# Handshake between GpSimd and VectorE over the paired layernorm statistics of the first pass

A Trainium2 kernel in raw Bass, reviewed for correctness before it was run.

## The reference

~~~python
import numpy as np
import jax
import jax.numpy as jnp
def _softmax(x, axis=-1):
    return jax.nn.softmax(x, axis=axis)
def _gelu(x):
    return jax.nn.gelu(x, approximate=True)
def _silu(x):
    return jax.nn.silu(x)
def _sigmoid(x):
    return jax.nn.sigmoid(x)
def _layernorm(x, axis=-1, eps=1e-05):
    m = jnp.mean(x, axis=axis, keepdims=True)
    v = jnp.var(x, axis=axis, keepdims=True)
    return (x - m) / jnp.sqrt(v + eps)
def _scatter_add(tgt, idx, src, axis=0):
    return tgt.at[idx].add(src)
def _segment_sum(src, seg, n):
    return jax.ops.segment_sum(src, seg, n)
kernel_name = 'mk_flamingo_gated_d2_seqx_r4_d2bd43'
def setup_inputs(seed: int=0):
    np.random.seed(seed)
    _w = jnp.asarray
    def _rec_inputs():
        import jax
        import jax.numpy as jnp
        _rk = jax.random.key(seed)
        x = -0.0002928 + 1 * jax.random.normal(jax.random.fold_in(_rk, 1), (128, 128, 256), jnp.float32)
        _lenS = 128 - jax.random.randint(jax.random.fold_in(_rk, 7), (128,), 0, max(1, 128 // 4) + 1, jnp.int32)
        _lenS2 = 128 - jax.random.randint(jax.random.fold_in(_rk, 8), (128,), 0, max(1, 128 // 4) + 1, jnp.int32)
        _ctx_1024P = jax.random.normal(jax.random.fold_in(_rk, 11), (128, 16, 256), jnp.float32)
        _ctx_1024c = jax.random.dirichlet(jax.random.fold_in(_rk, 511), 0.3 * jnp.ones((16,), jnp.float32), (128, 128))
        _ctx_1024t = jnp.einsum('bsk,bkd->bsd', _ctx_1024c, _ctx_1024P)
        _ctx_1024t = _ctx_1024t * jax.lax.rsqrt(jnp.mean(jnp.square(_ctx_1024t)) + 1e-12) * 0.953939
        ctx_1024 = -1.39393e-06 + 0.999914 * (_ctx_1024t + 0.3 * jax.random.normal(jax.random.fold_in(_rk, 611), (128, 128, 256), jnp.float32))
        _validS = jnp.arange(128)[None, :] < _lenS[:, None]
        _validS2 = jnp.arange(128)[None, :] < _lenS2[:, None]
        _causal = jnp.tril(jnp.ones((128, 128), dtype=bool))
        mask_BxSxS2_ik1 = jnp.where(jnp.broadcast_to(_validS2[:, None, :], (128, 128, 128)), 1, 0).astype(jnp.int32)
        _g = jax.random.normal(jax.random.fold_in(_rk, 9001), (2, 2), jnp.float32)
        _g = jnp.sign(_g) * jnp.maximum(jnp.abs(_g), 1.0) + (_g == 0) * 1.0
        g_xattn = _g[0]
        g_ffn = _g[1]
        return (x, ctx_1024, mask_BxSxS2_ik1, g_xattn, g_ffn)
    x, ctx_1024, mask_BxSxS2_ik1, g_xattn, g_ffn = _rec_inputs()
    def _L0_xattn_setup():
        import jax, jax.numpy as jnp
        import numpy as np
        HEADS = 16
        key = jax.random.key(seed)
        k1, k2, k3 = jax.random.split(key, 3)
        B, S, D = (2, 512, 256)
        return {'query': jax.random.normal(k1, (B, S, D), dtype=jnp.float32), 'key': jax.random.normal(k2, (B, S, D), dtype=jnp.float32), 'value': jax.random.normal(k3, (B, S, D), dtype=jnp.float32)}
    _L0_xattn_all = _L0_xattn_setup()
    _L0_xattn_in = {k: v for k, v in _L0_xattn_all.items() if k in ()}
    del _L0_xattn_all
    def _L0_ffn_setup():
        import jax, jax.numpy as jnp
        import numpy as np
        FEATURES = 256
        D_IN = 256
        def fp8_gemm_optimized(x, input_scale, kernel, kernel_scale):
            s_in = input_scale[0]
            s_k = kernel_scale[0]
            x_q = (x.astype(jnp.float32) / s_in).astype(jnp.float8_e4m3fn)
            k_q = (kernel.astype(jnp.float32) / s_k).astype(jnp.float8_e4m3fn)
            y = jnp.dot(x_q.astype(jnp.float32), k_q.astype(jnp.float32), preferred_element_type=jnp.float32)
            return y * (s_in * s_k)
        key = jax.random.key(seed)
        kx, kk, kb = jax.random.split(key, 3)
        x = jax.random.normal(kx, (4, 2048, D_IN), dtype=jnp.float32)
        limit = np.sqrt(6.0 / (D_IN + FEATURES)).astype(np.float32)
        kernel = jax.random.uniform(kk, (D_IN, FEATURES), dtype=jnp.float32, minval=-limit, maxval=limit).astype(jnp.bfloat16)
        input_scale = jnp.ones((1,), dtype=jnp.float32)
        kernel_scale = jnp.ones((1,), dtype=jnp.float32)
        bias = jnp.zeros((FEATURES,), dtype=jnp.bfloat16)
        return {'x': x, 'kernel': kernel, 'input_scale': input_scale, 'kernel_scale': kernel_scale, 'bias': bias}
    _L0_ffn_all = _L0_ffn_setup()
    _L0_ffn_in = {k: v for k, v in _L0_ffn_all.items() if k in ('kernel', 'input_scale', 'kernel_scale', 'bias')}
    del _L0_ffn_all
    def _L1_xattn_setup():
        import jax, jax.numpy as jnp
        import numpy as np
        INPUT_DIM = 256
        HEADS = 16
        D_K = INPUT_DIM // HEADS
        B, S = (4, 512)
        key = jax.random.key(seed)
        ks = jax.random.split(key, 12)
        scale = 1.0 / np.sqrt(INPUT_DIM)
        inp = {'q': jax.random.normal(ks[0], (B, S, INPUT_DIM), jnp.float32), 'k': jax.random.normal(ks[1], (B, S, INPUT_DIM), jnp.float32), 'v': jax.random.normal(ks[2], (B, S, INPUT_DIM), jnp.float32), 'mask': jax.random.randint(ks[3], (B, S, S), 0, 2, jnp.int32), 'Wq': jax.random.normal(ks[4], (INPUT_DIM, INPUT_DIM), jnp.float32) * scale, 'bq': jnp.zeros((INPUT_DIM,), jnp.float32), 'Wk': jax.random.normal(ks[5], (INPUT_DIM, INPUT_DIM), jnp.float32) * scale, 'bk': jnp.zeros((INPUT_DIM,), jnp.float32), 'Wv': jax.random.normal(ks[6], (INPUT_DIM, INPUT_DIM), jnp.float32) * scale, 'bv': jnp.zeros((INPUT_DIM,), jnp.float32), 'Wo': jax.random.normal(ks[7], (INPUT_DIM, INPUT_DIM), jnp.float32) * scale, 'bo': jnp.zeros((INPUT_DIM,), jnp.float32)}
        return inp
    _L1_xattn_all = _L1_xattn_setup()
    _L1_xattn_in = {k: v for k, v in _L1_xattn_all.items() if k in ('Wq', 'bq', 'Wk', 'bk', 'Wv', 'bv', 'Wo', 'bo')}
    del _L1_xattn_all
    def _L1_ffn_setup():
        import jax, jax.numpy as jnp
        import numpy as np
        EPS = 1e-05
        THRESHOLD = 0.7
        QMAX = 127.0
        def _fake_quant_act(x):
            scale = jnp.maximum(jnp.max(jnp.abs(x)), 1e-08) / QMAX
            q = jnp.round(jnp.clip(x / scale, -QMAX, QMAX)) * scale
            return x + jax.lax.stop_gradient(q - x)
        def _ternary_quant_weight(w):
            absw = jnp.abs(w)
            delta = THRESHOLD * jnp.mean(absw)
            mask = (absw > delta).astype(w.dtype)
            alpha = jnp.sum(absw * mask) / jnp.maximum(jnp.sum(mask), 1.0)
            wq = alpha * jnp.sign(w) * mask
            return w + jax.lax.stop_gradient(wq - w)
        key = jax.random.key(seed)
        k1, k2 = jax.random.split(key)
        B, S, D_IN, D_OUT = (4, 2048, 256, 256)
        x = jax.random.normal(k1, (B, S, D_IN), dtype=jnp.float32)
        weight = jax.random.normal(k2, (D_OUT, D_IN), dtype=jnp.float32) * np.sqrt(2.0 / D_IN)
        gamma = jnp.ones((D_IN,), dtype=jnp.float32)
        beta = jnp.zeros((D_IN,), dtype=jnp.float32)
        return {'x': x, 'weight': weight, 'gamma': gamma, 'beta': beta}
    _L1_ffn_all = _L1_ffn_setup()
    _L1_ffn_in = {k: v for k, v in _L1_ffn_all.items() if k in ('weight', 'gamma', 'beta')}
    del _L1_ffn_all
    return {'x': x, 'ctx_1024': ctx_1024, 'mask_BxSxS2_ik1': mask_BxSxS2_ik1, 'g_xattn': g_xattn, 'g_ffn': g_ffn, 'L0_ffn_kernel': _L0_ffn_in['kernel'], 'L0_ffn_input_scale': _L0_ffn_in['input_scale'], 'L0_ffn_kernel_scale': _L0_ffn_in['kernel_scale'], 'L0_ffn_bias': _L0_ffn_in['bias'], 'L1_xattn_Wq': _L1_xattn_in['Wq'], 'L1_xattn_bq': _L1_xattn_in['bq'], 'L1_xattn_Wk': _L1_xattn_in['Wk'], 'L1_xattn_bk': _L1_xattn_in['bk'], 'L1_xattn_Wv': _L1_xattn_in['Wv'], 'L1_xattn_bv': _L1_xattn_in['bv'], 'L1_xattn_Wo': _L1_xattn_in['Wo'], 'L1_xattn_bo': _L1_xattn_in['bo'], 'L1_ffn_weight': _L1_ffn_in['weight'], 'L1_ffn_gamma': _L1_ffn_in['gamma'], 'L1_ffn_beta': _L1_ffn_in['beta']}
def reference(x, ctx_1024, mask_BxSxS2_ik1, g_xattn, g_ffn, L0_ffn_kernel, L0_ffn_input_scale, L0_ffn_kernel_scale, L0_ffn_bias, L1_xattn_Wq, L1_xattn_bq, L1_xattn_Wk, L1_xattn_bk, L1_xattn_Wv, L1_xattn_bv, L1_xattn_Wo, L1_xattn_bo, L1_ffn_weight, L1_ffn_gamma, L1_ffn_beta):
    import jax
    import jax.numpy as jnp
    def _L0_xattn_ref(query, key, value):
        import jax, jax.numpy as jnp
        import numpy as np
        HEADS = 16
        B, S, D = query.shape
        H = HEADS
        dh = D // H
        q = query.reshape(B, S, H, dh)
        k = key.reshape(B, S, H, dh)
        v = value.reshape(B, S, H, dh)
        scale = 1.0 / jnp.sqrt(jnp.asarray(dh, dtype=query.dtype))
        scores = jnp.einsum('bqhd,bkhd->bhqk', q, k) * scale
        probs = jax.nn.softmax(scores, axis=-1)
        out = jnp.einsum('bhqk,bkhd->bqhd', probs, v)
        return out.reshape(B, S, D)
    def _L0_ffn_ref(x, kernel, input_scale, kernel_scale, bias):
        import jax, jax.numpy as jnp
        import numpy as np
        FEATURES = 256
        D_IN = 256
        def fp8_gemm_optimized(x, input_scale, kernel, kernel_scale):
            s_in = input_scale[0]
            s_k = kernel_scale[0]
            x_q = (x.astype(jnp.float32) / s_in).astype(jnp.float8_e4m3fn)
            k_q = (kernel.astype(jnp.float32) / s_k).astype(jnp.float8_e4m3fn)
            y = jnp.dot(x_q.astype(jnp.float32), k_q.astype(jnp.float32), preferred_element_type=jnp.float32)
            return y * (s_in * s_k)
        dtype = jnp.bfloat16
        x = x.astype(dtype)
        orig_shape = x.shape
        x2 = x.reshape(-1, x.shape[-1])
        y = fp8_gemm_optimized(x2, input_scale, kernel, kernel_scale)
        y = y.astype(dtype) + bias
        return y.reshape(orig_shape[:-1] + (FEATURES,))
    def _L1_xattn_ref(q, k, v, mask, Wq, bq, Wk, bk, Wv, bv, Wo, bo):
        import jax, jax.numpy as jnp
        import numpy as np
        INPUT_DIM = 256
        HEADS = 16
        D_K = INPUT_DIM // HEADS
        B, S = (4, 512)
        bs = q.shape[0]
        def proj(x, W, b):
            return (x @ W.T + b).reshape(bs, -1, HEADS, D_K).transpose(0, 2, 1, 3)
        qh, kh, vh = (proj(q, Wq, bq), proj(k, Wk, bk), proj(v, Wv, bv))
        scores = jnp.einsum('bhqd,bhkd->bhqk', qh, kh) / jnp.sqrt(jnp.float32(D_K))
        scores = jnp.where(mask[:, None] == 0, jnp.float32(-1000000000.0), scores)
        attn = jax.nn.softmax(scores, axis=-1)
        ctx = jnp.einsum('bhqk,bhkd->bhqd', attn, vh)
        concat = ctx.transpose(0, 2, 1, 3).reshape(bs, -1, INPUT_DIM)
        return concat @ Wo.T + bo
    def _L1_ffn_ref(x, weight, gamma, beta):
        import jax, jax.numpy as jnp
        import numpy as np
        EPS = 1e-05
        THRESHOLD = 0.7
        QMAX = 127.0
        def _fake_quant_act(x):
            scale = jnp.maximum(jnp.max(jnp.abs(x)), 1e-08) / QMAX
            q = jnp.round(jnp.clip(x / scale, -QMAX, QMAX)) * scale
            return x + jax.lax.stop_gradient(q - x)
        def _ternary_quant_weight(w):
            absw = jnp.abs(w)
            delta = THRESHOLD * jnp.mean(absw)
            mask = (absw > delta).astype(w.dtype)
            alpha = jnp.sum(absw * mask) / jnp.maximum(jnp.sum(mask), 1.0)
            wq = alpha * jnp.sign(w) * mask
            return w + jax.lax.stop_gradient(wq - w)
        mu = jnp.mean(x, axis=-1, keepdims=True)
        var = jnp.mean(jnp.square(x - mu), axis=-1, keepdims=True)
        xn = (x - mu) * jax.lax.rsqrt(var + EPS) * gamma + beta
        xq = _fake_quant_act(xn)
        wq = _ternary_quant_weight(weight)
        return jnp.einsum('bsi,oi->bso', xq, wq)
    x = x + jnp.tanh(g_xattn[0]) * _L0_xattn_ref(_layernorm(x, axis=-1), ctx_1024, ctx_1024)
    x = x + jnp.tanh(g_ffn[0]) * _L0_ffn_ref(_layernorm(x, axis=-1), L0_ffn_kernel, L0_ffn_input_scale, L0_ffn_kernel_scale, L0_ffn_bias)
    x = x + jnp.tanh(g_xattn[1]) * _L1_xattn_ref(_layernorm(x, axis=-1), ctx_1024, ctx_1024, mask_BxSxS2_ik1, L1_xattn_Wq, L1_xattn_bq, L1_xattn_Wk, L1_xattn_bk, L1_xattn_Wv, L1_xattn_bv, L1_xattn_Wo, L1_xattn_bo)
    x = x + jnp.tanh(g_ffn[1]) * _L1_ffn_ref(_layernorm(x, axis=-1), L1_ffn_weight, L1_ffn_gamma, L1_ffn_beta)
    return x
_drawn_inputs = setup_inputs
def setup_inputs(seed=0):
    import zlib
    import numpy as np
    out = dict(_drawn_inputs(seed))
    spreads = {'g_ffn': (-1.0, 0.2),
     'L0_ffn_bias': (0.0, 0.1),
     'L1_xattn_bq': (0.0, 0.515),
     'L1_xattn_bk': (0.0, 0.8),
     'L1_xattn_bv': (0.0, 0.1),
     'L1_xattn_bo': (0.0, 0.1),
     'L1_ffn_gamma': (1.0, 0.2),
     'L1_ffn_beta': (0.0, 0.1)}
    factors = {}
    for name, (base, spread) in spreads.items():
        noise = np.random.default_rng([zlib.crc32(name.encode()), seed]).standard_normal(out[name].shape)
        drawn = base * np.exp(spread * noise) if base else spread * noise
        out[name] = jnp.asarray(drawn.astype(out[name].dtype))
    for name, factor in factors.items():
        out[name] = (out[name] * factor).astype(out[name].dtype)
    return out
~~~

## The kernel before

This version failed with a data race:

~~~text
RaceCondition: Single-core race (core 0)
WRITE(a_stat) without proper synchronization with prior op READ(a_stat) which is Pool instruction #20, but this WRITE is only synchronized with Pool instructions through #9.
Prior Instruction I-680 :  PL TensorTensor out=[dt.float32@a_var_set:[[4, 128], [1, 4]]] in=[dt.float32@a_stat_set+1:[[16, 128], [2, 4]], dt.float32@eps_col_set:[[2, 128], [0, 4]]] op=AluOpType.add  update:S[pool_own]++1
Current Instruction I-3329 : DVE BNStatsAggregate wait:S[vec_own]>=1 out=[dt.float32@a_stat_set+4:[[16, 128], [1, 2]]] in=[dt.float32@st6_set:[[6, 128], [1, 6]]]  update:S[vec_own]++1
~~~

Parts that the change does not touch are left out, as marked.

~~~python
from contextlib import ExitStack
import concourse.bass as bass
from concourse import mybir
FP32 = mybir.dt.float32
BF16 = mybir.dt.bfloat16
I32 = mybir.dt.int32
U32 = mybir.dt.uint32
ALU = mybir.AluOpType
ACT = mybir.ActivationFunctionType
AX = mybir.AxisListType
P = 128
D = 256
H = 16
DH = D // H
G = 4
HG = H // G
DC = D // P
BLK = P // DH
SHIFT_ROW = 7 * DH
VW = DH + 1
RING = 4
UNROLL = 2 * RING
EPS = 1e-5
SCALE = float(DH) ** -0.5
MASKED = -float(2 ** 32)
ROUND = 1.5 * 2.0 ** 23
# ... lines 27 to 31 left out
EXPONENT = 0x7F800000
QMAX = 127.0
THRESHOLD = 0.7
def build(nc, x, ctx, mask, g_xattn, g_ffn, f8_kernel, in_scale, kernel_scale, f8_bias,
          wq, bq, wk, bk, wv, bv, wo, bo, w_tern, gamma, beta, out):
    NB = x.shape[0]
# ... lines 38 to 44 left out
    with stack:
        def sb(name, shape, dt):
            return stack.enter_context(nc.sbuf_tensor(name, shape, dt))
        def ps(name, shape, dt):
            return stack.enter_context(nc.psum_tensor(name, shape, dt))
        def sem(name):
            return stack.enter_context(nc.semaphore(name))
        X = sb("X", [P, NB * D], FP32)
# ... lines 53 to 73 left out
        QK = [sb(f"QK{n}", [P, G, 2, HG * DH], FP32) for n in range(RING)]
# ... lines 75 to 77 left out
        V = [sb(f"V{n}", [P, H, VW], FP32) for n in range(RING)]
        probs = [sb(f"probs{n}", [P, HG, P], FP32) for n in range(2)]
        U = [t[:, :, :, :].rearrange("p g w n -> p (g w n)").rearrange("p (c t) -> p c t", c=4) for t in QK]
        UM = [parts[n // 2][:, n % 2 * 16:n % 2 * 16 + 16, :, :].rearrange("p a b d -> p (a b d)").bitcast(FP32)
# ... lines 82 to 100 left out
        shift = sb("shift", [P, 2 * H], BF16)
        shift_T = sb("shift_T", [2 * H, P], BF16)
        rden = sb("rden", [P, H], FP32)
        attn = sb("attn", [P, D], FP32)
        ff_xy = sb("ff_xy", [P, 2, D], BF16)
        ff_t = sb("ff_t", [P, D], FP32)
        ff_e = sb("ff_e", [P, D], FP32)
        a_y = ff_t[:, :].bitcast(BF16).rearrange("p (b n) -> p b n", b=2)
        ff_qq = sb("ff_qq", [P, 2, D], BF16)
        ff_q = [ff_qq[:, n, :] for n in range(2)]
        ff_qT2 = sb("ff_qT2", [P, 2 * DC, P], BF16)
        ff_qT = ff_qT2[:, 0:DC, :]
        heads_eo = sb("heads_eo", [P, 2], FP32)
        a_stat = sb("a_stat", [P, 2, 4, 2], FP32)
        a_rstd = sb("a_rstd", [P, 2, 4], FP32)
        a_shift = sb("a_shift", [P, 2, 4], FP32)
        a_var = sb("a_var", [P, 4], FP32)
        zero_col = sb("zero_col", [P, 1], FP32)
        xn = ff_xy[:, :, :].rearrange("p c n -> p (c n)").bitcast(FP32)
        ctx_t = [QK[2][:, :, :, :].rearrange("p g w n -> p (g w n)")[:, n * D:(n + 1) * D] for n in range(2)]
        in_T = QK[3][:, :, :, :].rearrange("p g w n -> p g (w n)")
        attn_nT = in_T[:, 0:DC, :]
        c_x = [t[:, :, :, :].rearrange("p g w n -> p (g w n)")[:, 0:D] for t in QK]
        c_q = [t[:, :, :, :].rearrange("p g w n -> p (g w n)")[:, D:2 * D] for t in QK]
        mask_t = [ff_q[n].bitcast(I32) for n in range(2)]
        mask_z = zeros[:, 0:P]
        mask_b = [f8_w[:, n // 2, n % 2 * P:(n % 2 + 1) * P] for n in range(RING)]
        mask_T = [f8_bias_bc[:, n * P:(n + 1) * P] for n in range(2)]
        mask_s = [sb(f"mask_s{n}", [P, 3], FP32) for n in range(RING)]
        max_pair = ps("bank_max", [P, 2, HG, P], FP32)
        exp_pair = ps("bank_exp", [P, 2, HG, P], FP32)
        bank_max = [max_pair[:, n, :, :] for n in range(2)]
        bank_exp = [exp_pair[:, n, :, :] for n in range(2)]
        bank_t = [ps(f"bank_t{n}", [P, 512], FP32) for n in range(2)]
        bank_o = ps("bank_o", [P, 512], FP32)
        bank_m = ps("bank_m", [P, 512], FP32)
        bank_tb = [b[:, :].bitcast(BF16) for b in bank_t]
        bank_mb = bank_m[:, :].bitcast(BF16)
        bank_xb = [b.rearrange("p h t -> p (h t)").bitcast(BF16) for b in bank_max]
        scratch = stk[0][:, :, :, :].rearrange("p w h t -> p (w h t)").bitcast(FP32)
        ones = stk[1][:, :, :, :].rearrange("p w h t -> p (w h t)").bitcast(FP32)[:, 0:P]
        block = stack.enter_context(nc.Block())
        consts_in = sem("consts_in")
        weights_in = sem("weights_in")
        ident_made = sem("ident_made")
        gates_made = sem("gates_made")
        set_w_T = sem("set_w_T")
        set_w_out = sem("set_w_out")
        tern_sum = sem("tern_sum")
        tern_tot = sem("tern_tot")
        tern_made = sem("tern_made")
        setup_done = sem("setup_done")
        pass_ends = [sem(f"pass_end{n}") for n in range(3)]
        pool_own = sem("pool_own")
        vec_own = sem("vec_own")
        x_in = [sem(f"x_in{n}") for n in range(UNROLL)]
        ctx_in = [sem(f"ctx_in{n}") for n in range(RING)]
        mask_in = [sem(f"mask_in{n}") for n in range(2)]
        stats_made = sem("stats_made")
        rstd_made = sem("rstd_made")
        xn_made = sem("xn_made")
        high_made = sem("high_made")
        rest_made = sem("rest_made")
        mid_made = sem("mid_made")
        low_made = sem("low_made")
        v_made = sem("v_made")
        parts_made = sem("parts_made")
        stack_T = sem("stack_T")
        stack_out = sem("stack_out")
        max_scores = sem("max_scores")
        max_read = sem("max_read")
        shift_made = sem("shift_made")
        shift_Td = sem("shift_Td")
        shift_out = sem("shift_out")
        shift_in = sem("shift_in")
        scores = sem("scores")
        probs_made = sem("probs_made")
        attn_made = sem("attn_made")
        attn_out = sem("attn_out")
        attn_back = sem("attn_back")
        attn_read = sem("attn_read")
        fstats_made = sem("fstats_made")
        frstd_made = sem("frstd_made")
        grid_made = sem("grid_made")
        norm_made = sem("norm_made")
        fx_made = sem("fx_made")
        m_made = sem("m_made")
        y_out = sem("y_out")
        attn_x = sem("attn_x")
        x_added = sem("x_added")
        fq_made = sem("fq_made")
        fq_T = sem("fq_T")
        fq_out = sem("fq_out")
        fy_made = sem("fy_made")
        slot_used = sem("slot_used")
        ctx_used = sem("ctx_used")
        mask_used = sem("mask_used")
        in_Td = sem("in_Td")
        in_out = sem("in_out")
        qk_made = sem("qk_made")
        v_proj = sem("v_proj")
        qkv_read = sem("qkv_read")
        last_T = sem("last_T")
        last_out = sem("last_out")
        qk_biased = sem("qk_biased")
        mask_Td = sem("mask_Td")
        mask_out = sem("mask_out")
        cn_made = sem("cn_made")
        cn_T = sem("cn_T")
        cn_out = sem("cn_out")
        y_made = sem("y_made")
        y_read = sem("y_read")
        last_normed = sem("last_normed")
        last_scaled = sem("last_scaled")
        c_centred = sem("c_centred")
        c_scaled = sem("c_scaled")
        c_levels = sem("c_levels")
        scale_in = sem("scale_in")
        scale_all = sem("scale_all")
        x_done = sem("x_done")
        stored = [sem(f"stored{n}") for n in range(RING)]
        def head(n, which, h):
            return stk[n][:, which, h, :]
        def part(n, b, which=None):
            if which is None:
                return parts[n][:, :, b, :]
            v = parts[n][:, :, :, :].rearrange("p (g w h) b d -> p g w h b d", g=G, w=2)
            return v[:, :, which, :, b, :]
        def two(n, which, b):
            v = parts[n][:, :, :, :].rearrange("p (g w h) b d -> p g w h (b d)", g=G, w=2)
            return v[:, :, which, :, b * DH:(b + 2) * DH]
        def steps(run, lo, hi, first, last, engine, close=lambda: None):
            def outside(i):
                run(i, i % RING, lambda off: 0 <= i + off < NB)
                close()
            for i in range(lo, first):
                outside(i)
            with engine.Fori(first, last - UNROLL + 1, UNROLL) as i:
                for k in range(UNROLL):
                    run(i + k, (first + k) % RING, lambda off: True)
                close()
            for i in range(last, hi):
                outside(i)
        def steps_a(run, engine, close=lambda: None):
            def outside(i):
                run(i, i % UNROLL, lambda off: 0 <= i + off < NB)
                close()
            for i in range(A_LO, A_FIRST):
                outside(i)
            with engine.Fori(A_FIRST, A_LAST - UNROLL + 1, UNROLL) as i:
                for k in range(UNROLL):
                    run(i + k, (A_FIRST + k) % UNROLL, lambda off: True)
                close()
            for i in range(A_LAST, A_HI):
                outside(i)
        A_LO, A_HI, A_FIRST, A_LAST = -7, NB + 7, 8, 8 + (NB - 16) // UNROLL * UNROLL
        B_LO, B_HI, B_FIRST, B_LAST = -4, NB + 4, 4, 4 + (NB - 8) // UNROLL * UNROLL
        def xs(b):
            if isinstance(b, int):
                return X[:, b * D:(b + 1) * D]
            return X[:, bass.ds(b * D, D)]
        def xs2(b):
            if isinstance(b, int):
                return X[:, b * D:(b + 2) * D]
            return X[:, bass.ds(b * D, 2 * D)]
        def at(t, b):
            return t[:, b, :] if isinstance(b, int) else t[:, bass.ds(b, 1), :].rearrange("p o n -> p (o n)")
        def col(t, b, w=1):
            return t[:, b:b + 1] if isinstance(b, int) else t[:, bass.ds(b, 1)]
        @block.sync
        def _(sp):
# ... lines 272 to 304 left out
                        sp.wait_ge(ctx_used, 1)
                        sp.sem_inc(ctx_used, -1)
                    s = k % 2
                    sp.dma_start(ctx_t[s], at(ctx_d, i + 4)).then_inc(ctx_in[s], 16)
                    if live(2):
                        sp.wait_ge(mask_used, 1)
                        sp.sem_inc(mask_used, -1)
                    sp.dma_start(mask_t[k % 2], at(mask_d, i + 4)).then_inc(mask_in[k % 2], 16)
                if live(0):
                    sp.wait_ge(shift_out, 1)
                    sp.sem_inc(shift_out, -1)
                    sp.dma_start(stk[k % 2][SHIFT_ROW:SHIFT_ROW + 2, 0, :, :], shift_T[:, :]).then_inc(shift_in, 16)
            steps(step_b, B_LO, B_HI, B_FIRST, B_LAST, sp)
            sp.drain().then_inc(pass_ends[1], 1)
            sp.wait_ge(pass_ends[1], 5)
            def step_c(i, k, live):
                sp.wait_ge(x_done, 1)
                sp.sem_inc(x_done, -1)
                sp.dma_start(at(out_d, i), xs(i)).then_inc(stored[k], 16)
            with sp.Fori(0, NB - UNROLL + 1, UNROLL) as i:
                for k in range(UNROLL):
                    step_c(i + k, k % RING, None)
            for k in range(RING):
                sp.wait_ge(stored[k], 16 * (NB // RING))
        @block.gpsimd
        def _(pool):
            own = [0]
            def mine(ins):
                own[0] += 1
                ins.then_inc(pool_own, 1)
            def settle():
                pool.wait_ge(pool_own, own[0])
            def hand_back():
                mine(pool.drain())
                pool.wait_ge(pool_own, own[0])
                pool.sem_inc(pool_own, -own[0])
                own[0] = 0
            mine(nc.gpsimd.memset(ident[:, :], 0.0))
            mine(nc.gpsimd.memset(identf[:, :], 0.0))
            settle()
            for m in (ident, identf):
                nc.gpsimd.affine_select(out=m[:, :], in_=m[:, :], compare_op=ALU.not_equal, fill=1.0, base=0,
                                        pattern=[[-1, P]], channel_multiplier=1).then_inc(ident_made, 1)
            mine(nc.gpsimd.memset(eps_col[:, 0:1], EPS))
            mine(nc.gpsimd.memset(eps_col[:, 1:2], -0.5))
            mine(nc.gpsimd.memset(zeros[:, :], 0.0))
            mine(nc.gpsimd.memset(zero_col[:, :], 0.0))
            mine(nc.gpsimd.memset(sh, 0.0))
            mine(nc.gpsimd.memset(ones_b, 1.0))
            for v in V:
                mine(nc.gpsimd.memset(v[:, :, :], 1.0))
            settle()
            def inverse_root(dst, tmp, var):
                mine(nc.gpsimd.tensor_tensor(tmp, var, eps_col[:, 0:1], ALU.add))
                settle()
                return nc.gpsimd.tensor_tensor(dst, tmp, eps_col[:, 1:2], ALU.pow)
            def split_parts(k2, k4):
                pool.wait_ge(high_made, 1)
                pool.sem_inc(high_made, -1)
                nc.gpsimd.tensor_tensor(rest[:, :].rearrange("p (h d) -> p h d", d=DH),
                                        QK[k4][:, :, :, :].rearrange("p g w (h d) -> p (g w h) d", d=DH),
                                        part(k2, 0), ALU.subtract).then_inc(rest_made, 1)
            def split_low(k2):
                pool.wait_ge(mid_made, 1)
                pool.sem_inc(mid_made, -1)
                nc.gpsimd.tensor_tensor(part(k2, 2), rest[:, :].rearrange("p (h d) -> p h d", d=DH),
                                        part(k2, 1), ALU.subtract).then_inc(low_made, 1)
            def step_a(i, k, live):
                odd = k % 2 == 1
                if not odd and live(-6):
                    pool.wait_ge(grid_made, 1)
                    pool.sem_inc(grid_made, -1)
                    mine(nc.gpsimd.tensor_tensor(a_t, a_t, a_e, ALU.add))
                    settle()
                    nc.gpsimd.tensor_tensor(ff_qq[:, :, :].rearrange("p b n -> p (b n)"), a_t, a_e, ALU.subtract)\
                      .then_inc(fq_made, 1)
                if odd and (live(3) or live(-5)):
                    s = k // 2 % 2
                    pool.wait_ge(stats_made, 1)
                    pool.sem_inc(stats_made, -1)
                    mine(nc.gpsimd.tensor_tensor(a_var[:, :], a_stat[:, s, :, 1],
                                                 eps_col[:, 0:1].broadcast_to([P, 4]), ALU.add))
                    mine(nc.gpsimd.tensor_tensor(a_shift[:, s, :], zero_col[:, 0:1].broadcast_to([P, 4]),
                                                 a_stat[:, s, :, 0], ALU.subtract))
                    settle()
                    mine(nc.gpsimd.tensor_tensor(a_rstd[:, s, :], a_var[:, :],
                                                 eps_col[:, 1:2].broadcast_to([P, 4]), ALU.pow))
                    settle()
                    nc.gpsimd.tensor_tensor(a_shift[:, s, :], a_shift[:, s, :], a_rstd[:, s, :], ALU.mult)\
                      .then_inc(norm_made, 1)
                if live(1):
                    s = (k + 1) % RING
                    pool.wait_ge(in_out, 1)
                    pool.sem_inc(in_out, -1)
                    mine(nc.gpsimd.tensor_scalar(UM[s][:, :, 0, :], U[s], heads_eo[:, 0:1], 0.0, ALU.mult, ALU.add))
                    nc.gpsimd.tensor_scalar(UM[s][:, :, 1, :], U[s], heads_eo[:, 1:2], 0.0, ALU.mult, ALU.add)\
                      .then_inc(m_made, 1)
                    v_ins = nc.gpsimd.tensor_scalar(V[s][:, :, 0:DH], a_ctx[s].rearrange("p (h d) -> p h d", d=DH),
                                                    gate[:, 0:1], 0.0, ALU.mult, ALU.add)
                    if live(5):
                        mine(v_ins)
                        settle()
                        pool.sem_inc(v_made, 1)
                        pool.sem_inc(slot_used, 1)
                    else:
                        v_ins.then_inc(v_made, 1)
                if live(-3):
                    pool.wait_ge(attn_x, 1)
                    pool.sem_inc(attn_x, -1)
                    pool.sem_inc(attn_read, 1)
                    nc.gpsimd.tensor_tensor(xs(i - 3), xs(i - 3), attn[:, :], ALU.add).then_inc(x_added, 1)
            hand_back()
            steps_a(step_a, pool, hand_back)
            pool.drain().then_inc(pass_ends[0], 1)
            pool.wait_ge(pass_ends[0], 5)
            def step_b(i, k, live):
                if live(-3):
                    pool.wait_ge(fstats_made, 1)
                    pool.sem_inc(fstats_made, -1)
                    s = (k + 1) % 2
                    inverse_root(rstd_f[s][:, 0:1], rstd_f[s][:, 1:2], stat_f[s][:, 1:2]).then_inc(frstd_made, 1)
                if live(3):
                    pool.wait_ge(stats_made, 1)
                    pool.sem_inc(stats_made, -1)
                    s = (k + 3) % RING
                    inverse_root(rstd[s][:, 0:1], rstd[s][:, 1:2], stat[s][:, 1:2]).then_inc(rstd_made, 1)
                if live(-4):
                    pool.wait_ge(last_normed, 1)
                    pool.sem_inc(last_normed, -1)
                    mine(nc.gpsimd.tensor_tensor(ff_t[:, :], ff_t[:, :], gamma_bc[:, :], ALU.mult))
                    settle()
                    nc.gpsimd.tensor_tensor(ff_t[:, :], ff_t[:, :], beta_bc[:, :], ALU.add).then_inc(last_scaled, 1)
                if live(2):
                    split_parts(k % 2, k % 2)
                    mine(nc.gpsimd.tensor_tensor(xs(i + 2), xs(i + 2), bo_bc[:, :], ALU.add))
                    split_low(k % 2)
            steps(step_b, B_LO, B_HI, B_FIRST, B_LAST, pool, hand_back)
            pool.wait_ge(scale_in, 1)
            nc.gpsimd.partition_all_reduce(nmax[:, 1:2], nmax[:, 0:1], P, bass.bass_isa.ReduceOp.max)\
              .then_inc(scale_all, 1)
            pool.drain().then_inc(pass_ends[1], 1)
            pool.wait_ge(pass_ends[1], 5)
            def step_c(k):
                pool.wait_ge(c_scaled, 1)
                pool.sem_inc(c_scaled, -1)
                nc.gpsimd.tensor_tensor(c_q[k], c_q[k], beta_bc[:, :], ALU.add)\
                  .then_inc(c_levels, 1)
            with pool.Fori(0, NB - UNROLL + 1, UNROLL):
                for k in range(UNROLL):
                    step_c(k % RING)
        @block.scalar
        def _(act):
            act.wait_ge(consts_in, 16 * 12)
            nc.scalar.activation(gate[:, :], gate[:, :], ACT.Tanh).then_inc(gates_made, 1)
            for n in range(4):
                act.wait_ge(set_w_T, n + 1)
                nc.scalar.activation(wT[n][:, :, :].rearrange("p c n -> p (c n)"), bank_t[n % 2][:, :], ACT.Copy)\
                  .then_inc(set_w_out, 1)
            act.wait_ge(set_w_T, 5)
            nc.scalar.activation(tern[:, :, :].rearrange("p c n -> p (c n)"), bank_t[0][:, :], ACT.Copy)\
              .then_inc(tern_made, 1)
            def copy_stack(k2, g, bank=None):
                act.wait_ge(stack_T, g + 1)
                bank = g % 2 if bank is None else bank
                nc.scalar.activation(stk[k2][:, :, g * HG:(g + 1) * HG, :].rearrange("p w h t -> p w (h t)"),
                                     bank_tb[bank].rearrange("p (w n) -> p w n", w=2), ACT.Copy).then_inc(stack_out, 1)
            def exp_group(g):
                act.wait_ge(scores, g + 1)
                nc.scalar.activation(probs[g % 2][:, :, :], bank_exp[g % 2][:, :, :], ACT.Exp,
                                     scale=SCALE).then_inc(probs_made, 1)
            def copy_shift():
# ... lines 476 to 499 left out
            def step_a(i, k, live):
                odd = k % 2 == 1
                if live(-2):
                    exp_pair_of(1)
# ... lines 504 to 508 left out
                if live(-1):
                    act.wait_ge(shift_Td, 1)
                    act.sem_inc(shift_Td, -1)
                    nc.scalar.activation(sh_T[(k + 1) % 2], bank_tb[1][:, 0:4 * P], ACT.Copy).then_inc(shift_out, 1)
                if odd and live(-7):
                    act.wait_ge(fy_made, 1)
                    act.sem_inc(fy_made, -1)
                    nc.scalar.activation(a_y.rearrange("p b n -> p (b n)"), bank_m[:, :], ACT.Copy,
                                         scale=scales[:, 3:4]).then_inc(y_out, 1)
                if odd and (live(3) or live(-5)):
                    act.wait_ge(norm_made, 1)
                    act.sem_inc(norm_made, -1)
                if odd and live(-5):
                    normed(ff_xy[:, 0, :], i - 5, k // 2 % 2, 0)
                    normed(ff_xy[:, 1, :], i - 4, k // 2 % 2, 1).then_inc(fx_made, 1)
                if not odd and live(2):
                    for n in range(2):
                        normed(a_xn[n], i + 2 + n, (k // 2 + 1) % 2, 2 + n).then_inc(xn_made, 1)
                if live(-2):
                    exp_pair_of(0)
                if not odd and live(-6):
                    act.wait_ge(fq_T, 1)
                    act.sem_inc(fq_T, -1)
# ... lines 532 to 595 left out
        def _(vec):
# ... lines 597 to 648 left out
            settle()
            v.reduce_sum(nmax[:, 0:1], absw, AX.X).then_inc(tern_sum, 1)
            vec.wait_ge(tern_tot, 1)
            mine(v.tensor_scalar(nmax[:, 1:2], bank_m[:, 0:1], 1.0 / (D * D), THRESHOLD, ALU.mult, ALU.mult))
            settle()
            mine(v.tensor_scalar(nmax[:, 2:3], nmax[:, 1:2], -1.0, None, ALU.mult))
            above, below, kept = (scratch[:, n * 2 * D:(n + 1) * 2 * D] for n in range(3))
            mine(v.tensor_scalar(kept, absw, nmax[:, 1:2], None, ALU.is_gt))
            settle()
            mine(v.reduce_sum(nmax[:, 3:4], kept, AX.X))
            mine(v.tensor_tensor(kept, absw, kept, ALU.mult))
            settle()
            mine(v.reduce_sum(nmax[:, 4:5], kept, AX.X))
            mine(v.tensor_scalar(above, wt, nmax[:, 1:2], None, ALU.is_gt))
            mine(v.tensor_scalar(below, wt, nmax[:, 2:3], None, ALU.is_lt))
            settle()
            v.tensor_tensor(wt, above, below, ALU.subtract).then_inc(tern_sum, 1)
            vec.wait_ge(tern_tot, 2)
            mine(v.tensor_scalar(nmax[:, 5:6], bank_m[:, 1:2], 1.0, None, ALU.max))
            settle()
            mine(v.reciprocal(nmax[:, 6:7], nmax[:, 5:6]))
            settle()
            mine(v.tensor_tensor(alpha[:, :], bank_m[:, 2:3], nmax[:, 6:7], ALU.mult))
            vec.wait_ge(gates_made, 1)
            mine(v.tensor_scalar(bo_bc[:, :], bo_bc[:, :], gate[:, 1:2], None, ALU.mult))
            settle()
            v.tensor_tensor(alpha[:, :], alpha[:, :], gate[:, 3:4], ALU.mult).then_inc(setup_done, 1)
            hand_back()
            def normed(dst, b, mean, rs):
                return v.tensor_scalar(dst, xs(b), mean, rs, ALU.subtract, ALU.mult)
            def parts_copies(k2):
                def copy(dst, src, last):
                    ins = v.tensor_copy(dst, src)
                    if last:
                        return ins
                    mine(ins)
                todo = []
                for which, same, pair in ((0, 3, 5), (1, 5, 3)):
                    todo.append((two(k2, which, pair), two(k2, which, 1)))
                    for b in range(2):
                        todo.append((part(k2, same + b, which), part(k2, 0, which)))
                return [lambda n=n: copy(*todo[n], n == 5) for n in range(6)]
            def max_group(g):
                vec.wait_ge(max_scores, g + 1)
                last = v.tensor_reduce(nmax[:, g * HG:(g + 1) * HG], bank_max[g % 2][:, :, :], axis=AX.X,
                                       op=ALU.max, negate=True)
                if g < G - 2:
                    last.then_inc(max_read, 1)
                else:
                    mine(last)
            def shift_high():
                vec.sem_inc(max_scores, -G)
                settle()
                return mine(v.tensor_copy(shift[:, 0:H], nmax[:, :]))
            def shift_low(n_hi):
                settle(n_hi)
                v.tensor_tensor(shift[:, H:2 * H], nmax[:, :], shift[:, 0:H], ALU.subtract).then_inc(shift_made, 1)
            bank_oh = bank_o[:, :].rearrange("p (h c) -> p h c", h=H)
            def attn_normed():
                return v.tensor_tensor(attn[:, :].rearrange("p (h d) -> p h d", d=DH), bank_oh[:, :, 0:DH],
                                       rden[:, :].rearrange("p (h o) -> p h o", o=1).broadcast_to([P, H, DH]),
                                       ALU.mult)
            sh_v = sh.rearrange("p (b i r) -> p i b r", b=4, i=4)
            def max_pair_of(n):
                vec.wait_ge(max_scores, 1)
                vec.sem_inc(max_scores, -1)
                return v.tensor_reduce(nmax[:, n * H // 2:(n + 1) * H // 2],
                                       max_pair[:, :, :, :].rearrange("p i h t -> p (i h) t"), axis=AX.X,
                                       op=ALU.max, negate=True)
            def step_a(i, k, live):
                odd = k % 2 == 1
                s, n = (k + 1) // 2 % 2, (k + 1) % 2
                if live(0):
                    max_pair_of(0).then_inc(max_read, 1)
                if live(-3):
                    vec.wait_ge(attn_back, 1)
                    vec.sem_inc(attn_back, -1)
                    n_rden = mine(v.reciprocal(rden[:, :], bank_oh[:, :, DH]))
                if live(5):
                    vec.wait_ge(x_in[(k + 5) % UNROLL], 16)
                    vec.sem_inc(x_in[(k + 5) % UNROLL], -16)
                    n_bn = mine(v.bn_stats(st6[:, :], xs(i + 5)))
                if live(-3):
                    settle(n_rden)
                    attn_normed().then_inc(attn_x, 1)
                if live(5):
                    settle(n_bn)
                    mine(v.bn_aggr(a_stat[:, s, 2 + n, :], st6[:, :]))
                if live(0):
                    n_max = mine(max_pair_of(1))
                    settle(n_max)
                    vec.sem_inc(max_read, 1)
                    n_hi = mine(v.tensor_copy(sh_v[:, :, :, 0], nmax[:, :].rearrange("p (i b) -> p i b", i=4)))
                if not odd and live(-8):
                    vec.wait_ge(y_out, 1)
                    vec.sem_inc(y_out, -1)
                    n_y = mine(v.tensor_tensor(a_y, a_y, f8_bias_bc[:, :].rearrange("p (b n) -> p b n", b=1)
                                               .broadcast_to([P, 2, D]), ALU.add))
                if live(-3):
                    vec.wait_ge(x_added, 1)
                    vec.sem_inc(x_added, -1)
                    n_bn = mine(v.bn_stats(st6f[:, :], xs(i - 3)))
                if not odd and live(-8):
                    settle(n_y)
                    mine(v.scalar_tensor_tensor(xs2(i - 8), a_y.rearrange("p b n -> p (b n)"), gate[:, 2:3],
                                                xs2(i - 8), ALU.mult, ALU.add))
                if live(0):
                    settle(n_hi)
                    v.tensor_tensor(sh_v[:, :, :, 1], nmax[:, :].rearrange("p (i b) -> p i b", i=4),
                                    sh_v[:, :, :, 0], ALU.subtract).then_inc(shift_made, 1)
                if live(-3):
                    settle(n_bn)
                    last = v.bn_aggr(a_stat[:, s, n, :], st6f[:, :])
                    if odd:
                        mine(last)
                    else:
                        last.then_inc(stats_made, 1)
                elif not odd and live(5):
                    settle()
                    vec.sem_inc(stats_made, 1)
                if odd and live(-5):
                    vec.wait_ge(fx_made, 1)
                    vec.sem_inc(fx_made, -1)
                    mine(v.tensor_scalar(a_t, ff_xy[:, :, :].rearrange("p b n -> p (b n)"), scales[:, 2:3], None,
                                         ALU.mult))
                    settle()
                    mine(v.tensor_scalar(a_e.bitcast(U32), a_t.bitcast(U32), EXPONENT, None, ALU.bitwise_and))
                    settle()
                    v.tensor_scalar(a_e, a_e, F8_LEAST, F8_ROUND, ALU.max, ALU.mult).then_inc(grid_made, 1)
            steps_a(step_a, vec, hand_back)
            vec.drain().then_inc(pass_ends[0], 1)
            vec.wait_ge(pass_ends[0], 5)
            for n in range(2):
                p7 = parts[n][:, :, 7, :].rearrange("p (g w h) d -> p g w h d", g=G, w=2)
                mine(v.memset(parts[n][:, :, 7, :], 0.0))
                settle()
                for g in range(G):
                    mine(v.memset(p7[:, g, 1, :, 0:2], 1.0))
            hand_back()
            def step_b(i, k, live):
                here, nxt = k % 2, (k + 1) % 2
                s2, s3 = (k + 2) % RING, (k + 3) % RING
                view = lambda t: t.rearrange("p (g n) -> p g n", g=G)
                if live(2):
                    n_bias = mine(v.tensor_scalar(ff_e[:, :], bqk_bc[:, 0, :], mask_s[s2][:, 2:3], None, ALU.mult))
                if live(-3):
                    vec.wait_ge(y_made, 1)
                    vec.sem_inc(y_made, -1)
                    n_x = mine(v.scalar_tensor_tensor(xs(i - 3), bank_m[:, D:2 * D], gate[:, 1:2], xs(i - 3),
                                                      ALU.mult, ALU.add))
                if live(0):
                    max_group(0)
                if live(-3):
                    settle(n_x)
                    vec.sem_inc(y_read, 1)
                    n_bnf = mine(v.bn_stats(st6f[:, :], xs(i - 3)))
                if live(0):
                    max_group(1)
                if live(-3):
                    settle(n_bnf)
                    v.bn_aggr(stat_f[nxt][:, :], st6f[:, :]).then_inc(fstats_made, 1)
                if live(-2):
                    vec.wait_ge(attn_back, 1)
                    vec.sem_inc(attn_back, -1)
                    n_rden = mine(v.reciprocal(rden[:, :], bank_oh[:, :, DH]))
                if live(3):
                    n_bn = mine(v.bn_stats(st6[:, :], xs(i + 3)))
                if live(-2):
                    settle(n_rden)
                    attn_normed().then_inc(cn_made, 1)
                if live(3):
# ... lines 820 to 921 left out
        def _(pe):
# ... lines 923 to 1029 left out
            def step_a(i, k, live):
                odd = k % 2 == 1
                now = k % RING if live(0) else None
                before = (k + 2) % RING if live(-2) else None
# ... lines 1034 to 1040 left out
                if live(1):
# ... lines 1042 to 1050 left out
                    last.then_inc(in_Td, 1)
                if odd and live(-7):
                    pe.wait_ge(fq_out, 1)
                    pe.sem_inc(fq_out, -1)
                if live(-1):
# ... lines 1056 to 1060 left out
                    last.then_inc(shift_Td, 1)
                if odd and live(-7):
                    for b in range(2):
                        for c in range(DC):
# ... lines 1065 to 1081 left out
                if live(-2):
                    pe.wait_ge(v_made, 1)
                    pe.sem_inc(v_made, -1)
                    weigh_pair((k + 2) % RING, 1)
                if not odd and live(-6):
                    pe.wait_ge(fq_made, 1)
                    pe.sem_inc(fq_made, -1)
# ... lines 1089 to 1210 left out
INPUTS = ['x', 'ctx_1024', 'mask_BxSxS2_ik1', 'g_xattn', 'g_ffn', 'L0_ffn_kernel', 'L0_ffn_input_scale',
# ... lines 1212 to 1214 left out
def kernel(**inputs):
# ... lines 1216 to 1220 left out
    for name in INPUTS:
        a = np.ascontiguousarray(inputs[name])
        arrays[f"in_{name}"] = a
        args.append(nc.dram_tensor(f"in_{name}", a.shape, mybir.dt.from_np(a.dtype), kind="ExternalInput").ap())
    shape = arrays["in_x"].shape
    args.append(nc.dram_tensor("out_y", shape, FP32, kind="ExternalOutput").ap())
# ... lines 1227 to 1230 left out
~~~

## The change

Pass A gathers layernorm statistics for four rows at a time in the two slots of `a_stat`. VectorE fills a slot over an odd and an even step, and GpSimd turns it into `a_rstd` and `a_shift`. The change adds the semaphore `stats_read`: GpSimd raises it once both of its reads of a slot have settled, and VectorE takes one count before it first writes that slot again. Guards on the first and last steps pair each wait with the read two steps earlier.

~~~diff
--- before.py
+++ after.py
@@ -182,8 +182,9 @@
         fstats_made = sem("fstats_made")
         frstd_made = sem("frstd_made")
         grid_made = sem("grid_made")
         norm_made = sem("norm_made")
+        stats_read = sem("stats_read")
         fx_made = sem("fx_made")
         m_made = sem("m_made")
         y_out = sem("y_out")
         attn_x = sem("attn_x")
@@ -386,8 +387,9 @@
                                                  eps_col[:, 0:1].broadcast_to([P, 4]), ALU.add))
                     mine(nc.gpsimd.tensor_tensor(a_shift[:, s, :], zero_col[:, 0:1].broadcast_to([P, 4]),
                                                  a_stat[:, s, :, 0], ALU.subtract))
                     settle()
+                    pool.sem_inc(stats_read, 1)
                     mine(nc.gpsimd.tensor_tensor(a_rstd[:, s, :], a_var[:, :],
                                                  eps_col[:, 1:2].broadcast_to([P, 4]), ALU.pow))
                     settle()
                     nc.gpsimd.tensor_tensor(a_shift[:, s, :], a_shift[:, s, :], a_rstd[:, s, :], ALU.mult)\
@@ -730,8 +732,11 @@
                     n_bn = mine(v.bn_stats(st6[:, :], xs(i + 5)))
                 if live(-3):
                     settle(n_rden)
                     attn_normed().then_inc(attn_x, 1)
+                if odd and (live(5) or live(-3)) and (live(1) or live(-7)):
+                    vec.wait_ge(stats_read, 1)
+                    vec.sem_inc(stats_read, -1)
                 if live(5):
                     settle(n_bn)
                     mine(v.bn_aggr(a_stat[:, s, 2 + n, :], st6[:, :]))
                 if live(0):
~~~

## The check

The check is the build for the chip, then a run in the instruction-level simulator with its race detector on. The run must end, and the outputs must be finite and agree with the reference within bounds. The ways it can end:

A. it passes
B. a data race: two accesses to the same memory (SBUF, PSUM or DRAM) that nothing orders, a PSUM bank conflict among them
C. a semaphore race: a wait that different increments can meet, or an increment or clear that is not ordered with a wait and can change what the wait sees
D. deadlock or hang: instructions wait on each other for ever, whether the build finds the cycle, the simulator stops, or the run times out
E. NaN or inf turns up in an output or on the way
F. wrong values: finite, but they differ from the reference by more than the check allows
G. a read of memory that was never written or still holds another tile's data, or an access out of bounds
H. the build refuses the kernel: no space, an operand or instruction that the hardware rules do not allow, or a check of the builder such as low-precision accumulation
I. the chip stops the program with an error

## The review, before the run

NB = 128, so pass A runs i = -7..134: head -7..7, loop 8..119, tail 120..134.

**The changed handshake**
- Slots: VectorE at odd i writes slot `(k + 1) // 2 % 2`, and the even step after it writes the same slot. GpSimd reads that slot at i+2 with `s = k // 2 % 2`. VectorE reuses it at i+4, so the wait at odd i must cover GpSimd's step i-2.
- Guard: GpSimd's `live(3) or live(-5)` seen from i-2 is `live(1) or live(-7)`, which is what the diff writes.
- Counts: GpSimd raises at odd -3..131, 68 times. VectorE waits at odd -1..129, 66 times. The first wait takes the raise of step -3. Two counts are left over and nobody waits on them again.
- The reported race was the write at i = -1 against the read at -3. It is now ordered, because both reads are `mine(...)` and `settle()` precedes `pool.sem_inc(stats_read, 1)`.
- The even-step writes and the `live(-3)` writes follow the wait in VectorE's program order.
- Deadlock: VectorE at i needs GpSimd at i-2, which needs `stats_made` from VectorE at i-3. From i = 4 on, the `x_added` wait of step i-1 already implies this. There is no cycle.
- `stats_made`: 68 raises at even -4..130 and 68 waits. `norm_made` matches too.
- Accumulating counts have one raising engine and one consumer, the pattern `v_made` already uses.

**Other buffers of the paired pipeline**
- `a_shift`/`a_rstd`: GpSimd rewrites a slot four steps later, after `in_out` in the head or after `grid_made` (through ACT's `fx_made`) in the tail. Safe.
- `ff_xy`: VectorE's read, then `grid_made`, GpSimd, `norm_made`, then ACT's next write. Safe.
- `a_t`, `ff_qq`, `ff_qT2`, `bank_m`: each next write lies behind the same loop of semaphores. Safe as far as shown.
- `attn`, `rden`, `st6`, `st6f`: covered by `x_added` or by later `settle` calls. Safe.

**Least trusted: `a_y`, the bf16 view of `ff_t`, in the tail**

It is a single buffer. ACT writes it at odd i (`if odd and live(-7)`). VectorE adds the bias into it and reads it in `scalar_tensor_tensor` at even i+1 (`live(-8)`). ACT writes it again at i+2. No semaphore hands it back.

In the steady state the order comes indirectly. ACT first waits `shift_Td` under `live(-1)`. That needs VectorE's `shift_made`, issued under `live(0)` after the `scalar_tensor_tensor`. From i = 129 on, `live(-1)` is false.

Take ACT step 131, pair (124, 125):
- It waits only `fy_made`. Behind that stand `fq_out` (ACT 130), `fq_T` (PE 130), `fq_made` (GpSimd 130) and `grid_made` (VectorE 129).
- VectorE's use of the previous pair (122, 123) is at step 130, later than anything in that chain.
- `norm_made` at step 131 would cover it through `stats_made` of step 130, but ACT waits for it after the `a_y` activation.
- Step 133 against VectorE 132 has the same shape, and step 129 against 128 probably does.

The Trainium skill's "Trainium Architecture — The Big Picture" says the engines run in parallel and synchronise only through semaphores, so nothing visible closes this gap. The omitted ACT and PE lines could still hold an ordering wait. The previous run stopped at i = -1, so its report says nothing about the tail.

**Numerics and shapes**: the change moves no data and adds no operand.

Chances: A 0.28, B 0.60, C 0.03, D 0.04, E 0.01, F 0.02, G 0.01, H 0.01, I 0.00.

Forecast: B

## The result

The version failed with a data race.

~~~text
RaceCondition: Single-core race (core 0)
WRITE(nmax) without proper synchronization with prior op READ(nmax) which is DVE instruction #140, but this WRITE is only synchronized with DVE instructions through #138.
Prior Instruction I-3636 : DVE TensorTensor wait:S[vec_own]>=5 out=[dt.bfloat16@probs0_set+1:[[1024, 128], [32, 4], [128, 4]]] in=[dt.float32@nmax_set:[[16, 128], [1, 16]], dt.bfloat16@probs0_set:[[1024, 128], [32, 4], [128, 4]]] op=AluOpType.subtract  update:S[shift_made]++1
Current Instruction I-3641 : DVE TensorReduce out=[dt.float32@nmax_set:[[16, 128], [1, 8]]] in=[dt.float32@bank_max_set:[[1024, 128], [128, 8], [1, 128]]] op=AluOpType.max axis=AxisListType.X negate=True  update:S[max_read]++1
~~~

## The repair

A later version passed the same check. Against the failing version:

~~~diff
--- before.py
+++ after.py
@@ -110,18 +110,19 @@
         ff_q = [ff_qq[:, n, :] for n in range(2)]
         ff_qT2 = sb("ff_qT2", [P, 2 * DC, P], BF16)
         ff_qT = ff_qT2[:, 0:DC, :]
         heads_eo = sb("heads_eo", [P, 2], FP32)
         a_stat = sb("a_stat", [P, 2, 4, 2], FP32)
         a_rstd = sb("a_rstd", [P, 2, 4], FP32)
         a_shift = sb("a_shift", [P, 2, 4], FP32)
         a_var = sb("a_var", [P, 4], FP32)
         zero_col = sb("zero_col", [P, 1], FP32)
+        a_nmax = sb("a_nmax", [P, 2, H], FP32)
         xn = ff_xy[:, :, :].rearrange("p c n -> p (c n)").bitcast(FP32)
         ctx_t = [QK[2][:, :, :, :].rearrange("p g w n -> p (g w n)")[:, n * D:(n + 1) * D] for n in range(2)]
         in_T = QK[3][:, :, :, :].rearrange("p g w n -> p g (w n)")
         attn_nT = in_T[:, 0:DC, :]
         c_x = [t[:, :, :, :].rearrange("p g w n -> p (g w n)")[:, 0:D] for t in QK]
         c_q = [t[:, :, :, :].rearrange("p g w n -> p (g w n)")[:, D:2 * D] for t in QK]
         mask_t = [ff_q[n].bitcast(I32) for n in range(2)]
         mask_z = zeros[:, 0:P]
         mask_b = [f8_w[:, n // 2, n % 2 * P:(n % 2 + 1) * P] for n in range(RING)]
@@ -178,18 +179,19 @@
         attn_made = sem("attn_made")
         attn_out = sem("attn_out")
         attn_back = sem("attn_back")
         attn_read = sem("attn_read")
         fstats_made = sem("fstats_made")
         frstd_made = sem("frstd_made")
         grid_made = sem("grid_made")
         norm_made = sem("norm_made")
         stats_read = sem("stats_read")
+        y_used = sem("y_used")
         fx_made = sem("fx_made")
         m_made = sem("m_made")
         y_out = sem("y_out")
         attn_x = sem("attn_x")
         x_added = sem("x_added")
         fq_made = sem("fq_made")
         fq_T = sem("fq_T")
         fq_out = sem("fq_out")
         fy_made = sem("fy_made")
@@ -507,18 +509,21 @@
                     act.wait_ge(in_Td, 1)
                     act.sem_inc(in_Td, -1)
                     nc.scalar.activation(U[(k + 1) % RING].rearrange("p c t -> p (c t)"), bank_t[0][:, :], ACT.Copy)\
                       .then_inc(in_out, 1)
                 if live(-1):
                     act.wait_ge(shift_Td, 1)
                     act.sem_inc(shift_Td, -1)
                     nc.scalar.activation(sh_T[(k + 1) % 2], bank_tb[1][:, 0:4 * P], ACT.Copy).then_inc(shift_out, 1)
                 if odd and live(-7):
+                    if live(-9):
+                        act.wait_ge(y_used, 1)
+                        act.sem_inc(y_used, -1)
                     act.wait_ge(fy_made, 1)
                     act.sem_inc(fy_made, -1)
                     nc.scalar.activation(a_y.rearrange("p b n -> p (b n)"), bank_m[:, :], ACT.Copy,
                                          scale=scales[:, 3:4]).then_inc(y_out, 1)
                 if odd and (live(3) or live(-5)):
                     act.wait_ge(norm_made, 1)
                     act.sem_inc(norm_made, -1)
                 if odd and live(-5):
                     normed(ff_xy[:, 0, :], i - 5, k // 2 % 2, 0)
@@ -705,67 +710,67 @@
             def shift_low(n_hi):
                 settle(n_hi)
                 v.tensor_tensor(shift[:, H:2 * H], nmax[:, :], shift[:, 0:H], ALU.subtract).then_inc(shift_made, 1)
             bank_oh = bank_o[:, :].rearrange("p (h c) -> p h c", h=H)
             def attn_normed():
                 return v.tensor_tensor(attn[:, :].rearrange("p (h d) -> p h d", d=DH), bank_oh[:, :, 0:DH],
                                        rden[:, :].rearrange("p (h o) -> p h o", o=1).broadcast_to([P, H, DH]),
                                        ALU.mult)
             sh_v = sh.rearrange("p (b i r) -> p i b r", b=4, i=4)
-            def max_pair_of(n):
+            def max_pair_of(n, k2):
                 vec.wait_ge(max_scores, 1)
                 vec.sem_inc(max_scores, -1)
-                return v.tensor_reduce(nmax[:, n * H // 2:(n + 1) * H // 2],
+                return v.tensor_reduce(a_nmax[:, k2, n * H // 2:(n + 1) * H // 2],
                                        max_pair[:, :, :, :].rearrange("p i h t -> p (i h) t"), axis=AX.X,
                                        op=ALU.max, negate=True)
             def step_a(i, k, live):
                 odd = k % 2 == 1
                 s, n = (k + 1) // 2 % 2, (k + 1) % 2
                 if live(0):
-                    max_pair_of(0).then_inc(max_read, 1)
+                    max_pair_of(0, k % 2).then_inc(max_read, 1)
                 if live(-3):
                     vec.wait_ge(attn_back, 1)
                     vec.sem_inc(attn_back, -1)
                     n_rden = mine(v.reciprocal(rden[:, :], bank_oh[:, :, DH]))
                 if live(5):
                     vec.wait_ge(x_in[(k + 5) % UNROLL], 16)
                     vec.sem_inc(x_in[(k + 5) % UNROLL], -16)
                     n_bn = mine(v.bn_stats(st6[:, :], xs(i + 5)))
                 if live(-3):
                     settle(n_rden)
                     attn_normed().then_inc(attn_x, 1)
                 if odd and (live(5) or live(-3)) and (live(1) or live(-7)):
                     vec.wait_ge(stats_read, 1)
                     vec.sem_inc(stats_read, -1)
                 if live(5):
                     settle(n_bn)
                     mine(v.bn_aggr(a_stat[:, s, 2 + n, :], st6[:, :]))
                 if live(0):
-                    n_max = mine(max_pair_of(1))
+                    n_max = mine(max_pair_of(1, k % 2))
                     settle(n_max)
                     vec.sem_inc(max_read, 1)
-                    n_hi = mine(v.tensor_copy(sh_v[:, :, :, 0], nmax[:, :].rearrange("p (i b) -> p i b", i=4)))
+                    n_hi = mine(v.tensor_copy(sh_v[:, :, :, 0], a_nmax[:, k % 2, :].rearrange("p (i b) -> p i b", i=4)))
                 if not odd and live(-8):
                     vec.wait_ge(y_out, 1)
                     vec.sem_inc(y_out, -1)
                     n_y = mine(v.tensor_tensor(a_y, a_y, f8_bias_bc[:, :].rearrange("p (b n) -> p b n", b=1)
                                                .broadcast_to([P, 2, D]), ALU.add))
                 if live(-3):
                     vec.wait_ge(x_added, 1)
                     vec.sem_inc(x_added, -1)
                     n_bn = mine(v.bn_stats(st6f[:, :], xs(i - 3)))
                 if not odd and live(-8):
                     settle(n_y)
-                    mine(v.scalar_tensor_tensor(xs2(i - 8), a_y.rearrange("p b n -> p (b n)"), gate[:, 2:3],
-                                                xs2(i - 8), ALU.mult, ALU.add))
+                    v.scalar_tensor_tensor(xs2(i - 8), a_y.rearrange("p b n -> p (b n)"), gate[:, 2:3],
+                                           xs2(i - 8), ALU.mult, ALU.add).then_inc(y_used, 1)
                 if live(0):
                     settle(n_hi)
-                    v.tensor_tensor(sh_v[:, :, :, 1], nmax[:, :].rearrange("p (i b) -> p i b", i=4),
+                    v.tensor_tensor(sh_v[:, :, :, 1], a_nmax[:, k % 2, :].rearrange("p (i b) -> p i b", i=4),
                                     sh_v[:, :, :, 0], ALU.subtract).then_inc(shift_made, 1)
                 if live(-3):
                     settle(n_bn)
                     last = v.bn_aggr(a_stat[:, s, n, :], st6f[:, :])
                     if odd:
                         mine(last)
                     else:
                         last.then_inc(stats_made, 1)
                 elif not odd and live(5):
~~~

## Which parts matter

Each of these was run through the same check:

- only the part of the repair at lines 119 to 119 (from `xn = ff_xy[:, :, :].rearrange("p c n -> p (c n)").bitcast(FP32)`) of the failing version: failed with a data race, as before
- only the part of the repair at lines 187 to 187 (from `fx_made = sem("fx_made")`) of the failing version: failed with a data race, as before
- the repair without its part at lines 516 to 516 (from `act.wait_ge(fy_made, 1)`) of the failing version: failed with a data race ("RaceCondition: Single-core race (core 0) / WRITE(ff_t) without proper synchronization with prior op READ(ff_t) which is DVE instruction #1624, but this WRITE is only synchronized with DVE instructions through #1621. / Prior Instruction I-4278 : DVE TensorScalarPtr wait:S[vec_own]>=2 out=[dt.float32@X_set+30720:[[32768, 128], [1, 512]]] in=[dt.bfloat16@ff_t_set:[[512, 128], [1, 512]], dt.float32@gate_set+2:[[4, 128], [1, 1]], dt.float32@X_set+30720:[[32768, 128], [1, 512]]] op0=AluOpType.mult reverse0=False op1=AluOpType.add reverse1=False apply_transpose")

## Why

**The fault.** `nmax` is a single tensor in the failing version. VectorE overwrites its first half at the start of each pass A step with `live(0)`, and after an even step inside the loop nothing makes that write wait for the last read of the step before. After an odd loop step the `settle()` calls ahead of `grid_made` wait for instructions later than that read, and outside the loop `hand_back` follows each step.

The last read in a step is the low half of the shift:

`v.tensor_tensor(sh_v[:, :, :, 1], nmax[:, :]...` ending in `.then_inc(shift_made, 1)`

It raises `shift_made` and not `vec_own`, so it has no own count to settle on. The first write of the next step is `max_pair_of(0).then_inc(max_read, 1)`, which writes `nmax[:, 0:8]`. Its only wait is `vec.wait_ge(max_scores, 1)`.

**The message, counted out.** The prior instruction carries `wait:S[vec_own]>=5`, from `settle(n_hi)`. In the first unrolled step of a loop trip (k = 0, own count restarted) the counts are `n_rden` 1, `bn_stats` 2, `bn_aggr` 3, `n_max` 4, `n_hi` 5.

After `n_hi` come the bias add on `a_y`, the `bn_stats` into `st6f`, the `scalar_tensor_tensor` and the shift subtract. If the subtract is #140, the `scalar_tensor_tensor` is #139 and the `bn_stats` is #138.

The last own wait before the next step is `settle(n_bn)`, which waits for exactly that `bn_stats`. This is the tool's "only synchronized with DVE instructions through #138". The write that follows is `max_pair_of(0)` of k = 1.

Head steps 3 to 7 also settle at 5, but there `live(-8)` is false, so the subtract would directly follow the `bn_stats`. Which trip was caught is not counted out. VectorE's own `hand_back` is left out; the count assumes that it resets as GpSimd's printed one does.

The PE path did not help. The second `max_read` of a step is raised after `settle(n_max)`, before the shift subtract, so scores for the next step can be produced without the subtract having finished. The PE lines are partly left out, but the message shows that no order arrived that way.

**Relation to the change.** The `stats_read` handshake touches none of these lines. The `nmax` fault stands in the printed code before it. The earlier run stopped at the `a_stat` race first, and that report is gone.

**The repair.** The `a_nmax` lines remove the reported race: `a_nmax` has two slots, and `max_pair_of(n, k2)`, the copy and the subtract use slot `k % 2`. A slot is rewritten two steps after its read. In between, the loop step has `settle(n_rden)`, on an instruction later than the subtract. The report itself speaks of "DVE instructions through #138", so such a wait covers the earlier ones. This orders the accesses; it does not merely hide them.

The `y_used` lines cure a second, separate race on `a_y`, the view of `ff_t`. The repair without the ACT wait shows both facts: the `nmax` report is absent and a race on `ff_t` takes its place. There the reader writes `X_set+30720`; 30720 / 256 = 120, so it is `xs2(120)`, VectorE step 128. ACT's next write of `a_y` is in step 129. That run shows that the ACT wait is needed. That the `a_nmax` lines are needed too follows from the first report; the repair without them was not run.

The two declarations, each run alone, failed with a data race, as they must when nothing uses them.

A smaller cure for `nmax` alone might be to count the subtract with `mine`, settle it and then raise `shift_made` by `sem_inc`, as is done for the second `max_read`. Not run.

## On a chip

For `nmax`, no page shows harm: both accesses are on VectorE, whose queue the skill calls strict FIFO, and a `bn_aggr` stands between them. The VectorE page measures stale data for a read after a write on that engine, not for this write after a read, so the objection may be the checker's alone. The second race, ScalarE overwriting `a_y` while VectorE may still read it, is between independent engines and could spoil output rows.

## The review in hindsight

The letter was right, but the race that fired was not the one named. The review never listed `nmax`; its buffer list says "`attn`, `rden`, `st6`, `st6f`: covered by `x_added` or by later `settle` calls" and goes on to the tail. The printed VectorE code pointed to the fault, though the PE lines behind `max_scores` are partly left out. In an even loop step the subtract ends in `.then_inc(shift_made, 1)`, `settle(n_bn)` reaches only the `bn_stats` before it, and the next step's `max_pair_of(0)` waits for `max_scores` alone.

The sentence "The previous run stopped at i = -1, so its report says nothing about the tail" was true, but it held just as well for every step from 0 on, including the steady loop. The review used it only for the tail.

Its least trusted place was real. The run without the ACT wait reports a race on `ff_t` against `xs2(120)`, which is VectorE step 128 and, by the code, ACT step 129, a pair the review listed as "probably". Its worked example was the next pair. The handshake count of 68 raises against 66 waits fits the result: the `a_stat` report is gone.

## What to carry to other kernels

When a race report stops a run early, code that executes later has not been checked, so a fix for that report says nothing about the rest. For each buffer reused on one engine, find the last reader and ask which wait before the next write covers it; an instruction that raises only a cross-engine semaphore is not covered by a settle on an earlier own count. Check the steady loop with its unrolled steps as well as the tail, where guards such as `live(-1)` switch off the waits that ordered a buffer indirectly.
